# A change to a kernel

A Trainium2 kernel in raw Bass. Each change is traced through the code before it is run; then its result is given, and at the end why.

## The inputs

From the reference program:

~~~python
kernel_name = 'mk_decoder_preln_d1_seqx_r4_b5a06d'
~~~

The reference program's inputs, by name, type and shape:

~~~text
x: float32 [8, 256, 512]
ctx_1024: float32 [8, 256, 256]
fside_BxSx2_0: float32 [8, 256, 2]
L0_attn_wqkv: float32 [1536, 512]
L0_attn_wg: float32 [512, 512]
L0_attn_wo: float32 [512, 512]
L0_attn_gn_weight: float32 [8]
L0_attn_gn_bias: float32 [8]
L0_xattn_Wq: float32 [512, 512]
L0_xattn_Wkv: float32 [256, 1024]
L0_xattn_Wout: float32 [512, 512]
L0_xattn_bout: float32 [512]
L0_ffn_gate_w: float32 [8, 512]
L0_ffn_expert_fc1: float32 [8, 352, 512]
L0_ffn_expert_fc2: float32 [8, 352, 512]
L0_ffn_expert_proj: float32 [8, 512, 352]
L0_ffn_shared_fc1: float32 [1408, 512]
L0_ffn_shared_fc2: float32 [1408, 512]
L0_ffn_shared_proj: float32 [512, 1408]
L0_ffn_shared_gate_w: float32 [1, 512]
~~~

## The kernel

This version passes the check below. Parts that the changes do not touch are left out, as marked.

~~~python
from contextlib import ExitStack
import concourse.bass as bass
import numpy as np
from concourse import mybir
FP32 = mybir.dt.float32
FP32R = mybir.dt.float32r
FP16 = mybir.dt.float16
BF16 = mybir.dt.bfloat16
I32 = mybir.dt.int32
ALU = mybir.AluOpType
ACT = mybir.ActivationFunctionType
AX = mybir.AxisListType
P = 128
B, S, C = 8, 256, 512
# ... lines 15 to 19 left out
XH, XD, CTXW = 32, 16, 256
CKT = CTXW // P
E, FE, FS = 8, 352, 1408
SLOTS = (2 * NT * P + E - 1 + E * (P - 1)) // P
def as_f32(ap):
    return ap.bitcast(FP32)
# ... lines 26 to 31 left out
    def __init__(self, engine, sem, per=0, turn=0, base=0):
        self.engine, self.sem, self.per, self.turn, self.base, self.n = engine, sem, per, turn, base, 0
    def step(self, instruction):
        instruction.then_inc(self.sem, 1)
        self.n += 1
        self.engine.wait_ge(self.sem, self.turn * self.per + (self.base + self.n))
class First:
    def __init__(self, nc):
        def sb(stack, name, shape, dt=FP32):
            return stack.enter_context(nc.sbuf_tensor("a_first_" + name, shape, dt))
        with ExitStack() as view:
            self.xh, self.xl = (sb(view, k, [P, KT, S], FP32R) for k in ("xh", "xl"))
            self.ch, self.cl = (sb(view, k, [P, CKT, S], FP32R) for k in ("ch", "cl"))
            self.craw = sb(view, "craw", [P, CKT, S])
            ac, hi, bs = sb(view, "ac", [P, 2, 2, S]), sb(view, "hi", [P, 2, 2, S], FP32R), sb(view, "bs", [P, 2, 2, S])
        with ExitStack() as view:
            sb(view, "under_lo", [P, 2 * KT * S + 3 * CKT * S + 2 * 4 * S])
# ... lines 49 to 54 stand in the diff
            for which, packed in enumerate(packs):
                sp.dma_start(as_f32(packed[64 * e:64 * e + 3 * XD + 2, 4 * f:4 * f + 4, :]), pack_dram[g, which, :, at, f // 2, :])\
                    .then_inc(self.chunk_in[f], 16)
def retention(nc, X, slots, first, packs, table, x_dram, wa_dram, decay_dram, rot_dram, gn_dram, blk_dram, ident, ident_dram,
              wb_dram, ctx_dram, pos_dram, freq_dram, pack_dram, zero_dram, row_tables):
    TWO_PI = 2.0 * np.pi
    held = []
    with ExitStack() as mem:
        def sb(name, shape, dt=FP32):
            return mem.enter_context(nc.sbuf_tensor("a_" + name, shape, dt))
        def sem(name):
# ... lines 66 to 71 stand in the diff
        decay = sb("decay", [P, RH, 384])
        rot = sb("rot", [P, TB, 2, 2, ROT])
# ... lines 74 to 80 left out
        var, rstd, spare = sb("var", [P, TB]), sb("rstd", [P, TB]), sb("spare", [P, 1])
        two, power = sb("two", [P, 1]), sb("power", [P, 1])
# ... lines 83 to 89 stand in the diff
        ac0, hi0, bs0, lo0 = zip(first.kset, qset)
        xh, xl = sb("xh", [P, KT, S], FP32R), sb("xl", [P, KT, S], FP32R)
# ... lines 92 to 94 left out
        graw = sb("graw", [P, KT, S])
# ... lines 96 to 103 left out
        d, mish = u, n
        y, z = gc, u
        turns = gc[:, 0:1, :].rearrange("p o (k n) -> p (o k) n", k=2)
        def pb(name, shape):
            return mem.enter_context(nc.psum_tensor("a_" + name, shape, FP32))
        tp = pb("tp", [P, KT, S])
        gemm = pb("gemm", [P, 2, C])
        sc = pb("sc", [P, 2, 512])
# ... lines 112 to 118 stand in the diff
        raw_in = [sem("raw_in%d" % k) for k in range(NPIECE)]
        wh_done, wl_done = sem("wh_done"), sem("wl_done")
# ... lines 121 to 130 left out
        gc_done, u_done, n_done, d_done, mish_done = (sem(k) for k in ("gc_done", "u_done", "n_done", "d_done", "mish_done"))
# ... lines 132 to 134 left out
        pos_in, fix_out, filled, next_in = sem("pos_in"), sem("fix_out"), sem("filled"), [sem("next_in0"), sem("next_in1")]
        ang_done, csr_done, tab_mm, tab_read, next_done = (sem(k) for k in ("ang_done", "csr_done", "tab_mm", "tab_read", "next_done"))
# ... lines 137 to 140 left out
        def _(sp):
            def piece(n):
                c, cols = part(n)
                sp.dma_start(raw[:, c % 2, cols], wa_dram[c, :, cols]).then_inc(raw_in[n], 16)
# ... lines 145 to 164 left out
            for which in range(2):
                for g in range(B):
                    sp.dma_start(pack_dram[g, which, 3 * XD:3 * XD + 2, :, :, :].rearrange("r h c (a s) -> (r h c a) s", a=TB),
                                 fix[:, which, :]).then_inc(fix_out, 16)
# ... lines 169 to 171 left out
            sp.wait_ge(wl_done, NPIECE)
            for n in range(2):
# ... lines 174 to 179 stand in the diff
                for split, done, terms in ((hi0, rh0_done, ((0, 2), (0, 1))[which]), (lo0, rl0_done, ((1,), (2,))[which])):
                    sp.wait_ge(done, n + 1)
# ... lines 182 to 194 stand in the diff
            def transpose_x(b, first):
                pe.wait_ge(xn_done, b + 1)
                if not first:
# ... lines 198 to 202 left out
            def gemm_chunk(b, c, first, ks=range(KT)):
                if 0 in ks and (not first or c >= 2):
# ... lines 205 to 293 left out
            def turn_table(g):
                if g == 0:
                    pe.wait_ge(csr_done, 1)
                    pe.wait_ge(xl_done, B + 1)
                if g >= 2:
                    pe.wait_ge(tab_read, g - 1)
                for k in range(2):
                    for t in range(TB):
                        last = nc.tensor.transpose(tp[:, g % 2 * 2 + k, t * P:(t + 1) * P], csr[:, k, g * TB + t, :], ident[:, :])
                last.then_inc(tab_mm, 1)
            def first_k(n):
                pe.wait_ge(added, (B - 2) * 2 + 2 + n)
                if n == 0:
                    pe.wait_ge(next_low, 1)
                    pe.wait_ge(cl0_done, 1)
# ... lines 309 to 313 left out
                last.then_inc(kq_mm, 1)
            def first_q(n):
                pe.wait_ge(kq_read, n + 1)
                if n == 0:
                    pe.wait_ge(next_low, 2)
                for r in range(2):
                    for m in range(KT):
                        o = m * C + (2 * r + n) * P
                        last = matmul3(nc, gemm[:, n, r * S:(r + 1) * S], (qwh[:, o:o + P], qwl[:, o:o + P]),
                                       (first.xh[:, m, :], first.xl[:, m, :]), m == 0, m == KT - 1)
                last.then_inc(kq_mm, 1)
# ... lines 325 to 345 left out
            def last_body(b):
                output(b - 1)
                for p in range(KT):
                    if p + 1 < KT:
# ... lines 350 to 369 stand in the diff
            pe.wait_ge(xl_done, 1)
# ... lines 371 to 387 left out
        def _(dve):
# ... lines 389 to 399 left out
            def normalize(b):
# ... lines 401 to 403 left out
                for t in range(TB):
                    last = nc.vector.tensor_scalar(xn[:, t, :], tile_at(b, t), mv[:, t, 0:1], rstd[:, t:t + 1],
                                                   ALU.subtract, ALU.mult)
                last.then_inc(xn_done, 1)
            def x_low(b, high=xh, low=xl):
                dve.wait_ge(xh_done, b + 1)
                nc.vector.tensor_tensor(low[:, :, :], tp[:, :, :], as_f32(high[:, :, :]), ALU.subtract).then_inc(xl_done, 1)
            def first_take(which, n):
# ... lines 412 to 418 stand in the diff
                    last = nc.vector.tensor_tensor(dst[:, :, n, :], src, angle, ALU.mult)
                last.then_inc(kq_read, 1)
            def rotate(c, gb, first=False):
                dve.wait_ge(gemm_act, gb * 8 + c + 1)
                if not first or c:
# ... lines 424 to 449 left out
            def decayed(b, p):
                dve.wait_ge(sc_done, b * 4 + p + 1)
                dve.wait_ge(ret_done, b * 4 + p + 1)
                nc.vector.tensor_tensor(sd[:, p % 2, :, :], sc[:, :, 0:384], decay[:, 2 * p:2 * p + 2, :], ALU.mult)\
                    .then_inc(sd_done, 1)
            def reciprocals(pieces):
                for piece in pieces:
                    half = d[:, piece // 2, piece % 2 * P:(piece % 2 + 1) * P]
                    last = nc.vector.reciprocal(half, half)
                return last
# ... lines 460 to 485 left out
            def gate_products(own):
                own.step(nc.vector.tensor_tensor(n[:, :, :], n[:, :, :], d[:, :, :], ALU.mult))
                nc.vector.tensor_tensor(mish[:, :, :], n[:, :, :], graw[:, :, :], ALU.mult).then_inc(mish_done, 1)
# ... lines 489 to 500 left out
            def body(b, lead, base):
# ... lines 502 to 531 left out
                dve.wait_ge(mish_done, b + 1)
# ... lines 533 to 538 left out
            def last_body(b, base):
                own = Chain(dve, dve_own, 0, b, base)
                x_low(B, first.xh, first.xl)
                decayed(b, 0)
# ... lines 543 to 545 left out
                decayed(b, 1)
                dve.wait_ge(d_done, b + 1)
# ... lines 548 to 576 stand in the diff
            nc.vector.memset(gm[:, :, :], 0.0).then_inc(added, 1)
            own = Chain(dve, dve_own)
# ... lines 579 to 597 left out
            def low_piece(n):
                c, cols = part(n)
                dve.wait_ge(wh_done, n + 1)
                nc.vector.tensor_tensor(wl[c][:, cols], raw[:, c % 2, cols], as_f32(wh[c][:, cols]), ALU.subtract).then_inc(wl_done, 1)
# ... lines 602 to 626 left out
        def _(act):
# ... lines 628 to 653 left out
            def first_high(which, n):
                act.wait_ge(summed0, 2 * which + n + 1)
                nc.scalar.copy(hi0[which][:, :, n, :], ac0[which][:, :, n, :]).then_inc(rh0_done, 1)
            def body(b):
                act.wait_ge(tx_done, b + 2)
                nc.scalar.copy(xh[:, :, :], tp[:, :, :]).then_inc(xh_done, 1)
# ... lines 660 to 672 left out
                act.wait_ge(mish_done, b + 1)
# ... lines 674 to 676 left out
                nc.scalar.copy(zh[:, :, :], z[:, :, :]).then_inc(zh_done, 1)
                chunk_out(7, b + 1)
            def last_body(b):
                act.wait_ge(tx_done, B + 1)
                nc.scalar.copy(first.xh[:, :, :], tp[:, :, :]).then_inc(xh_done, 1)
                act.wait_ge(ctx0_in, 16)
                nc.scalar.copy(first.ch[:, :, :], first.craw[:, :, :]).then_inc(ch0_done, 1)
# ... lines 684 to 691 left out
                def table_out(a, z):
                    for g in range(a, z):
# ... lines 694 to 705 stand in the diff
                    nc.scalar.copy(zh[:, m, :], z[:, m, :]).then_inc(zh_done, 1)
                first_high(1, 1)
            def high_piece(n):
                c, cols = part(n)
                act.wait_ge(raw_in[n], 16)
                nc.scalar.copy(wh[c][:, cols], raw[:, c % 2, cols]).then_inc(wh_done, 1)
            high_piece(0)
            act.wait_ge(tx_done, 1)
            nc.scalar.copy(xh[:, :, :], tp[:, :, :]).then_inc(xh_done, 1)
# ... lines 715 to 734 left out
        def _(pool):
# ... lines 736 to 750 left out
            def first_sum(which, n):
                pool.wait_ge(kq_read, 2 * which + n + 1)
                ac, bs = ac0[which], bs0[which]
                nc.gpsimd.tensor_tensor(ac[:, 0, n, :], ac[:, 0, n, :], bs[:, 1, n, :], ALU.subtract)
                nc.gpsimd.tensor_tensor(ac[:, 1, n, :], bs[:, 0, n, :], ac[:, 1, n, :], ALU.add).then_inc(summed0, 1)
            def first_low(which, n):
                pool.wait_ge(rh0_done, 2 * which + n + 1)
                nc.gpsimd.tensor_tensor(lo0[which][:, :, n, :], ac0[which][:, :, n, :], as_f32(hi0[which][:, :, n, :]), ALU.subtract)\
                    .then_inc(rl0_done, 1)
            def body(b):
# ... lines 761 to 769 left out
                nc.gpsimd.tensor_tensor(zl[:, :, :], z[:, :, :], as_f32(zh[:, :, :]), ALU.subtract).then_inc(zl_done, 1)
            def last_body(b):
# ... lines 772 to 781 stand in the diff
                    first_low(1, n)
# ... lines 783 to 799 left out
def cross_attention(nc, X, Wa, Wb, first, csT, wb_dram, ctx_dram, bout_dram, pack_dram, ident, held, final, lead, ws_dram, gate_dram, const_dram, tri_dram):
    VW = 32
    HP = XH // 2
    with ExitStack() as mem:
        def sb(name, shape, dt=FP32):
            return mem.enter_context(nc.sbuf_tensor("b_" + name, shape, dt))
        def sem(name):
            return nc.alloc_semaphore("b_" + name)
# ... lines 808 to 811 left out
        ch, cl = sb("ch", [P, CKT, S], FP32R), sb("cl", [P, CKT, S], FP32R)
        xl = sb("xl", [P, KT, S], FP32R)
        craw = sb("craw", [P, CKT, S])
        pf = sb("pf", [P, 8, TB * S])
        vp = sb("vp", [P, TB * XH, VW])
# ... lines 817 to 820 left out
        ac = sb("ac", [P, 2, 2, S])
        with nc.sbuf_tensor("b_bs", [P, 2, 2, S], FP32) as bs:
            pass
        lo = sb("lo", [P, 2, 2, S], FP32R)
        hi = sb("hi", [P, 2, 2, S], FP32R)
# ... lines 826 to 835 left out
        raw = sb("raw", [P, 2048])
        def pb(name, shape):
            return mem.enter_context(nc.psum_tensor("b_" + name, shape, FP32))
        rt = pb("rt", [P, 4, 512])
# ... lines 840 to 846 stand in the diff
        ready, chunk_in = sem("ready"), first.chunk_in
        var_done, rstd_done, xn_done = sem("var_done"), sem("rstd_done"), sem("xn_done")
        ch_done, cl_done, fvar_done, frstd_done = sem("ch_done"), sem("cl_done"), sem("fvar_done"), sem("frstd_done")
# ... lines 850 to 901 left out
        def fresh(g):
            return isinstance(g, int) and g <= 0
        def second(g):
            return isinstance(g, int) and g == 1
# ... lines 906 to 913 stand in the diff
                for split, done, out, terms in ((hi, rh_done, hi_out, ((0, 2), (0, 1))[which]), (lo, rl_done, lo_out, ((1,), (2,))[which])):
                    sp.wait_ge(done, g * 4 + (n - 3))
                    sp.sem_inc(ready, 1)
                    for x in terms:
                        sp.dma_start(pack_dram[g, which, x * XD:(x + 1) * XD, :, c, :].rearrange("(r i) h s -> (i h) r s", r=2),
                                     as_f32(split[:, :, c, :])).then_inc(out[c], 16)
            def chunk(g, f):
                c = f // 2
                if f % 2 == 0 and not fresh(g):
                    sp.wait_ge(hi_out[c], g * 64)
# ... lines 924 to 930 stand in the diff
                    sp.wait_ge(st_mm, (g - 1) * HP + (4 * f + 4))
                first.load_chunk(sp, (kT, qT), pack_dram, g, f)
            def maxima(g, k):
                sp.wait_ge(mt_done, g * 4 + (k + 1))
                for c in range(2):
                    for e in range(2):
                        row = 64 * e + 48 + c
                        sp.dma_start(as_f32(qT[row:row + 1, 4 * k:4 * k + 4, :]),
                                     as_f32(mT[8 * c + e:8 * c + e + 7:2, k % 2, :])).then_inc(m_moved[k % 2], 16)
            def lead_loads():
                over(sp)
                sp.dma_start(lead.wraw[0][:, 1, :], ws_dram[0, :, :]).then_inc(lead.raw_in[0], 16)
                sp.dma_start(lead.graw[:, :, :], gate_dram).then_inc(lead.const_in, 16)
                sp.dma_start(lead.const[:, :], const_dram).then_inc(lead.const_in, 16)
                sp.dma_start(lead.tri[:, :], tri_dram).then_inc(lead.const_in, 16)
                sp.dma_start(lead.wraw[1][:, 1, :], ws_dram[1, :, :]).then_inc(lead.raw_in[1], 16)
            def body(b, live):
# ... lines 948 to 958 stand in the diff
                            if not fresh(b + d):
                                rotated_out(b + d, n)
                    for f in range(4):
                        for d in due(i, live, 4 * f - 4):
# ... lines 963 to 969 stand in the diff
        def _(pe):
            def rows(g, p):
# ... lines 972 to 974 left out
                for t in range(TB):
                    for e in range(2):
                        r = slice(64 * e, 64 * e + 3 * XD + 2)
# ... lines 978 to 1012 left out
            def use(g, what, n, parts):
# ... lines 1014 to 1025 left out
                elif what == "k":
                    if 0 in parts:
                        pe.wait_ge(cl_done, g)
# ... lines 1029 to 1063 left out
            def lead_turn(t):
# ... lines 1065 to 1071 left out
                    last = nc.tensor.transpose(gm[:, t % 2, m * P:(m + 1) * P], lead.xn[0][:, t, m * P:(m + 1) * P], ident[:, :])
# ... lines 1073 to 1078 stand in the diff
                        logits(b + d, p)
# ... lines 1080 to 1086 left out
                    if isinstance(b, int) and b == B and 4 <= i < 8:
                        lead_turn(i - 4)
                    if isinstance(b, int) and b == B and i == 10:
# ... lines 1090 to 1097 stand in the diff
                                use(b + d, what, n, parts)
            bodies(pe, body)
        @block.vector
        def _(dve):
# ... lines 1102 to 1116 left out
            def take(g, what, n):
                bank = BANK[what, n]
                src = gm[:, bank, :]
                a = slice(n % 2 * P, (n % 2 + 1) * P)
                if what in ("x", "o"):
                    high, low, done, ahead = (xh, xl, xh_done, 1) if what == "x" else (ah, al, ah_done, 0)
                    dve.wait_ge(done, g * 2 + (n + 1 - 2 * ahead))
                    nc.vector.tensor_tensor(low[:, :, a], src.rearrange("p (m s) -> p m s", s=P), as_f32(high[:, :, a]), ALU.subtract)\
                        .then_inc(gm_read[bank], 1)
                elif what in ("k", "q"):
                    dve.wait_ge(gm_mm[bank], uses(g, what, n))
                    if not (second(g) and what == "k"):
                        dve.wait_ge(lo_out[n], g * 32 + (-32 if what == "k" else -16))
                    for k, dst in enumerate((ac, bs)):
                        angle = csT[:, k, bass.ts(g, S)].rearrange("p (o s) -> p o s", o=1).to_broadcast([P, 2, S])
                        last = nc.vector.tensor_tensor(dst[:, :, n, :], src.rearrange("p (r s) -> p r s", s=S), angle, ALU.mult)
                    last.then_inc(gm_read[bank], 1)
                elif what == "w":
                    dve.wait_ge(gm_mm[bank], uses(g, what, n))
                    dve.wait_ge(bias_added, g + 1)
                    tile = X[:, g * TB + n, :]
                    nc.vector.tensor_tensor(tile, src, tile, ALU.add).then_inc(gm_read[bank], 1)
# ... lines 1139 to 1141 left out
                                        in_=rt[:, 0:2, :].rearrange("p e (t s) -> p e t s", s=S), op=ALU.max, axis=AX.X).then_inc(mx_done, 1)
            def negate(g, k, own):
                dve.wait_ge(mx_done, g * HP + (4 * k + 5))
                part = mx[:, :, 8 * k:8 * k + 8]
                if fresh(g) and k == 0:
                    dve.wait_ge(presets, 4)
                else:
                    dve.wait_ge(mt_mm, g * 4 + k)
                own.step(nc.vector.tensor_scalar(nm[:, :, 0:8].bitcast(FP32R), part, -1.0, None, ALU.mult))
                nc.vector.scalar_tensor_tensor(out=nm[:, :, 8:16], in0=part, scalar=-1.0, in1=nm[:, :, 0:8],
                                               op0=ALU.mult, op1=ALU.subtract).then_inc(nm_done, 1)
            def group(g, q, own):
# ... lines 1154 to 1156 left out
                own.step(nc.vector.reciprocal(rs[:, :], src[:, :, XD]))
                dst = attn[:, :, 64 * q:64 * q + 64].rearrange("p t (h d) -> p t h d", h=4)
                nc.vector.tensor_tensor(dst, src[:, :, 0:XD].rearrange("p (t h) d -> p t h d", t=TB),
                                        rs[:, :].rearrange("p (t h o) -> p t h o", t=TB, o=1).to_broadcast([P, TB, 4, XD]),
# ... lines 1161 to 1225 left out
            def lead_low(t):
                dve.wait_ge(lead.xh_done, t + 1)
                at = slice(t * P, (t + 1) * P)
                nc.vector.tensor_tensor(lead.xl[0][:, :, at], gm[:, t % 2, :].rearrange("p (m s) -> p m s", s=P),
                                        as_f32(lead.xh[0][:, :, at]), ALU.subtract).then_inc(lead.xl_done, 1)
            def low_weights():
                dve.wait_ge(wh_done, 1)
                nc.vector.tensor_tensor(wl[:, 2, :], raw[:, :], as_f32(wh[:, 2, :]), ALU.subtract).then_inc(wl_done, 1)
# ... lines 1234 to 1236 left out
        def _(act):
            def take(g, what, n):
                bank = BANK[what, n]
                src = gm[:, bank, :]
                a = slice(n % 2 * P, (n % 2 + 1) * P)
                if what in ("x", "o", "v"):
                    act.wait_ge(gm_mm[bank], uses(g, what, n))
                if what == "x":
                    if n == 0 and not (isinstance(g, int) and g < 3):
                        for t in range(TB):
                            act.wait_ge(gm_mm[BANK["w", t]], uses(g - 3, "w", t))
                    nc.scalar.copy(xh[:, :, a], src.rearrange("p (m s) -> p m s", s=P)).then_inc(xh_done, 1)
                elif what == "o":
                    if n == 0 and not (isinstance(g, int) and g + 2 >= B):
                        for c in range(2):
                            act.wait_ge(gm_mm[BANK["q", c]], uses(g + 2, "q", c))
                    nc.scalar.copy(ah[:, :, a], src.rearrange("p (m s) -> p m s", s=P)).then_inc(ah_done, 1)
                elif what == "v":
                    if not fresh(g):
                        act.wait_ge(v_read, g)
# ... lines 1257 to 1263 stand in the diff
                    act.wait_ge(hi_out[n % 2], g * 64 + (-32 if n >= 2 else -64))
                nc.scalar.copy(hi[:, :, n % 2, :], ac[:, :, n % 2, :]).then_inc(rh_done, 1)
            def maxima_out(g, k):
                act.wait_ge(mt_mm, g * 4 + (k + 1))
                if not (fresh(g) and k < 2):
                    act.wait_ge(m_moved[k % 2], g * 128 + k // 2 * 64)
                nc.scalar.copy(mT[:, k % 2, :], av[0:32, S:2 * S]).then_inc(mt_done, 1)
            def values_out(g, q):
                act.wait_ge(av_done, g * 8 + (q + 3))
                nc.scalar.copy(at[:, q % 2, :], av[:, 0:S]).then_inc(at_done, 1)
            def exponentials(g, p):
# ... lines 1275 to 1278 left out
                nc.scalar.activation(pf[:, s:s + 2, :], rt[:, 2:4, :], ACT.Exp, scale=XD ** -0.5, bias=zero[:, :]).then_inc(e_done, 1)
# ... lines 1280 to 1284 left out
            def lead_high(t):
                act.wait_ge(lead.tx_done, t + 1)
                nc.scalar.copy(lead.xh[0][:, :, t * P:(t + 1) * P], gm[:, t % 2, :].rearrange("p (m s) -> p m s", s=P))\
                    .then_inc(lead.xh_done, 1)
            def body(b, live):
                for i in range(T):
                    if isinstance(b, int) and b == 0:
# ... lines 1292 to 1299 stand in the diff
                        if 5 <= i < 9:
                            lead_high(i - 5)
                        if i == 0:
                            act.wait_ge(lead.const_in, 48)
                            nc.scalar.copy(lead.gwh[:, :, :], lead.graw[:, :, :]).then_inc(lead.gwh_done, 1)
                    for step, what, n in ENDS:
                        for d in due(i, live, step + 1):
                            if not (fresh(b + d) and step < 0):
                                take(b + d, what, n)
# ... lines 1309 to 1322 left out
            act.wait_ge(presets, 2)
            bodies(act, body)
        @block.gpsimd
        def _(pool):
# ... lines 1327 to 1329 left out
            def final_root(g):
                pool.wait_ge(fvar_done, g + 1)
                nc.gpsimd.tensor_tensor(frstd[:, bass.ts(g, TB)], fvar[:, bass.ts(g, TB)], power[:, :].to_broadcast([P, TB]), ALU.pow)\
# ... lines 1333 to 1339 stand in the diff
                c = n % 2
                nc.gpsimd.tensor_tensor(ac[:, 0, c, :], ac[:, 0, c, :], bs[:, 1, c, :], ALU.subtract)
                nc.gpsimd.tensor_tensor(ac[:, 1, c, :], bs[:, 0, c, :], ac[:, 1, c, :], ALU.add).then_inc(summed, 1)
            def low_rows(g, n):
                pool.wait_ge(rh_done, g * 4 + (n - 3))
                c = n % 2
                nc.gpsimd.tensor_tensor(lo[:, :, c, :], ac[:, :, c, :], as_f32(hi[:, :, c, :]), ALU.subtract).then_inc(rl_done, 1)
            def copy_values(g):
# ... lines 1348 to 1351 left out
                nc.gpsimd.tensor_tensor(vp[:, :, 0:XD], vn[:, :, :].rearrange("p t (h d) -> p (t h) d", d=XD),
                                        zero[:, :].rearrange("p (a b) -> p a b", b=1).to_broadcast([P, TB * XH, XD]), ALU.add).then_inc(v_read, 1)
            def add_bias(g):
                if not fresh(g):
                    pool.wait_ge(xn_done, g)
                pool.wait_ge(bout_in, 16)
# ... lines 1358 to 1361 left out
            def lead_split(k):
                pool.wait_ge(lead.raw_in[k], 16)
# ... lines 1364 to 1366 left out
                nc.gpsimd.tensor_tensor(w_k[:, 1, :], raw_k[:, 1, :], as_f32(w_k[:, 0, :]), ALU.subtract).then_inc(lead.w_done, 1)
            def body(b, live):
                for i in range(T):
                    if isinstance(b, int) and b == B and i == 0:
                        pool.wait_ge(nm_done, 4 * B)
                        lead_split(0)
                        pool.wait_ge(lead.gwh_done, 1)
                        nc.gpsimd.tensor_tensor(lead.gwl[:, :, :], lead.graw[:, :, :], as_f32(lead.gwh[:, :, :]), ALU.subtract)\
                            .then_inc(lead.gwl_done, 1)
                        lead_split(1)
                    for d in due(i, live, -16):
                        if not fresh(b + d):
                            low_context(b + d)
                    for d in due(i, live, -15):
                        if not fresh(b + d):
                            root(b + d)
                    if not (isinstance(b, int) and b > B):
                        for d in due(i, live, 38):
                            final_root(b + d)
                    for n, step in enumerate(SUMS):
                        for d in due(i, live, step + 1):
                            if not fresh(b + d):
                                low_rows(b + d, n)
                        for d in due(i, live, step):
                            if not fresh(b + d):
# ... lines 1392 to 1394 left out
                    for d in due(i, live, 9):
                        copy_values(b + d)
            nc.gpsimd.memset(power[:, :], -0.5).then_inc(presets, 1)
            nc.gpsimd.memset(zero[:, :], 0.0).then_inc(presets, 1)
            nc.gpsimd.memset(vp[:, :, :], 0.0).then_inc(presets, 1)
            nc.gpsimd.memset(nm[:, :, :], 0.0).then_inc(presets, 1)
            pool.wait_ge(presets, 4)
            nc.gpsimd.memset(vp[:, :, XD:XD + 1], 1.0).then_inc(presets, 1)
            pool.sem_inc(e_done, 1)
            pool.sem_inc(av_done, 2)
            pool.sem_inc(attn_done, 1)
            nc.clear_and_free_semaphores(held)
            bodies(pool, body)
class Lead:
    def __init__(self, nc):
        def sb(stack, name, shape, dt=FP32):
            return stack.enter_context(nc.sbuf_tensor("c_" + name, shape, dt))
        with ExitStack() as view:
            self.w = [sb(view, "w%d" % k, [P, 2, 3 * C], FP32R) for k in range(2)]
            self.graw = sb(view, "graw", [P, KT, P])
# ... lines 1415 to 1426 left out
            sb(view, "first", [P, NT, C])
# ... lines 1428 to 1430 left out
            sb(view, "gap", [P, KT * P * 2])
# ... lines 1432 to 1434 left out
        self.raw_in = [nc.alloc_semaphore("c_raw_in%d" % k) for k in range(3)]
        (self.const_in, self.high_done, self.w_done, self.gwh_done, self.gwl_done, self.shift_done, self.xn_done,
         self.tx_done, self.xh_done, self.xl_done) = (
            nc.alloc_semaphore("c_" + k) for k in ("const_in", "high_done", "w_done", "gwh_done", "gwl_done", "shift_done", "xn_done",
                                                   "tx_done", "xh_done", "xl_done"))
def feed_forward(nc, X, final, row_tables, lead, ws_dram, we_dram, ident, out_dram):
    G = NT // 4
# ... lines 1442 to 1444 left out
    NOW = STEPS - 2 * G
    UP = 2 * KT * FE
    PJ = 3 * C
    EW = UP + PJ
# ... lines 1449 to 1452 left out
    with ExitStack() as mem:
        def sb(name, shape, dt=FP32, stack=mem):
            return stack.enter_context(nc.sbuf_tensor("c_" + name, shape, dt))
        def pb(name, shape, stack=mem):
            return stack.enter_context(nc.psum_tensor("c_" + name, shape, FP32))
        def sem(name):
            return nc.alloc_semaphore("c_" + name)
# ... lines 1460 to 1511 left out
        raw_in, high_done, w_done, gwl_done = lead.raw_in, lead.high_done, lead.w_done, lead.gwl_done
        const_in, stored = lead.const_in, sem("stored")
        own_sem, presets = sem("dve_own"), sem("presets")
# ... lines 1515 to 1534 left out
        def held_raw(n):
            g, second = (n - NOW) % G, (n - NOW) // G
            return wraw[0][:, g // 2, g % 2 * C:(g % 2 + 1) * C] if second else keep[:, g, :]
        def held_low(n):
            g, second = (n - NOW) % G, (n - NOW) // G
# ... lines 1540 to 1553 left out
        def _(sp):
# ... lines 1555 to 1579 left out
        def _(pool):
# ... lines 1581 to 1593 left out
            def expert(e):
                k = (e + 2) % RING
                pool.wait_ge(ew_in[e % RING], 16 * (e // RING + 1))
                for part, (lo, hi) in enumerate(((0, UP), (UP, EW))):
                    high = ring[:, k * 2 * EW + lo:k * 2 * EW + hi]
                    low = ring[:, k * 2 * EW + EW + lo:k * 2 * EW + EW + hi]
                    raw = eraw[:, k, EW + lo:EW + hi]
# ... lines 1601 to 1650 left out
        def _(dve):
# ... lines 1652 to 1846 left out
        def _(act):
# ... lines 1848 to 1944 left out
        def _(pe):
# ... lines 1946 to 2161 left out
def decoder_layer(nc, ins, out_dram):
    with ExitStack() as mem:
# ... lines 2164 to 2169 left out
        with ExitStack() as attn:
            table = attn.enter_context(nc.sbuf_tensor("table", [P, 2, NT * P], FP32))
            Wa = attn.enter_context(nc.sbuf_tensor("weights_a", [P, 6, 2048], FP32R))
            first = First(nc)
            Wb = attn.enter_context(nc.sbuf_tensor("weights_b", [P, 4, 2048], FP32R))
            packs = [Wb[:, 2 * n:2 * n + 2, :].rearrange("p a (m s) -> p (a m) s", s=S) for n in (1, 0)]
# ... lines 2176 to 2195 left out
~~~

## The check

Each version is built for the chip and then run in the instruction-level simulator with its race detector on. The run must end, and the outputs must be finite and agree with the reference within bounds. A version can fail by a data race, a semaphore race, a deadlock, NaN or inf, wrong values, a read of memory that it has not written, or a refusal by the build. The simulator fills memory that was never written with NaN and refuses most reads of bytes that still belong to an earlier tile. The race detector takes semaphore waits and drains, with what follows from them, as order. Queue order serves between TensorE's matmuls and transposes, except in the row-tile case below; on another engine it does not order a compute instruction's write after an earlier compute instruction's read, whatever the distance. It also counts as data races, when nothing orders them, two engines on one PSUM bank and 32-partition quadrant, reads included; two matmuls from different row tiles of one tiling mode into one bank and quadrant; and two Pool instructions in which different Q7 cores both read or both write the same 16 partitions, the cores being counted from each operand's start partition. A wait on an engine's compute instruction covers its earlier compute instructions. Most reads of SBUF or PSUM bytes last written under another tensor's name are refused, padding included.

## Change 1, to the kernel above

~~~diff
--- before.py
+++ after.py
@@ -49,6 +49,7 @@
             lo = sb(view, "lo", [P, 2, 2, S], FP32R)
         self.kset = [ac, hi, bs, lo]
         self.chunk_in = [nc.alloc_semaphore("b_chunk_in%d" % f) for f in range(4)]
+        self.ctx_in, self.last_out = nc.alloc_semaphore("b_ctx_in"), nc.alloc_semaphore("b_last_out")
     def load_chunk(self, sp, packs, pack_dram, g, f):
         for e in range(2):
             at = slice(f % 2 * 8 + e, f % 2 * 8 + 8, 2)
@@ -66,6 +67,8 @@
             held.append(nc.alloc_semaphore("a_" + name))
             return held[-1]
         raw = table
+        with nc.sbuf_tensor("a_q_hi", [P, 2, 2, S], FP32R) as q_hi:
+            pass
         qT, kT = sb("qT", [P, KT, S]), sb("kT", [P, KT, S])
         wh, wl = [slots[k] for k in (0, 3, 6, 8, 2)], [slots[k] for k in (1, 4, 7, 9, 5)]
         qwh, kvh, qwl, kvl = (slots[k] for k in (0, 1, 3, 4))
@@ -83,7 +86,8 @@
         with nc.sbuf_tensor("a_csr", [P, 2, NT, P], FP32) as csr:
             pass
         with ExitStack() as view:
-            qset = [view.enter_context(nc.sbuf_tensor("a_q_" + k, [P, 2, 2, S], dt)) for k, dt in (("ac", FP32), ("hi", FP32R), ("bs", FP32))]
+            q_ac, _, q_bs = [view.enter_context(nc.sbuf_tensor("a_q_" + k, [P, 2, 2, S], FP32)) for k in ("ac", "gap", "bs")]
+            qset = [q_ac, q_hi, q_bs]
         with ExitStack() as view:
             view.enter_context(nc.sbuf_tensor("a_q_under_lo", [P, 4, 2, S], FP32))
             qset.append(view.enter_context(nc.sbuf_tensor("a_q_lo", [P, 2, 2, S], FP32R)))
@@ -112,7 +116,7 @@
         rt = pb("rt", [P, KT, S])
         ctx0_in, ch0_done, cl0_done = sem("ctx0_in"), sem("ch0_done"), sem("cl0_done")
         next_low, kq_mm, kq_read = sem("next_low"), sem("kq_mm"), sem("kq_read")
-        summed0, rh0_done, rl0_done, out0 = sem("summed0"), sem("rh0_done"), sem("rl0_done"), [sem("out0%d" % n) for n in range(3)]
+        summed0, rh0_done, rl0_done, out0 = sem("summed0"), sem("rh0_done"), sem("rl0_done"), [sem("out0%d" % n) for n in range(2)] + [first.last_out]
         NPIECE = 6
         x_in = [sem("x_in%d" % k) for k in range(3)]
         ident_in, rot_in, const_in = sem("ident_in"), sem("rot_in"), sem("const_in")
@@ -174,6 +178,8 @@
                 sp.dma_start(raw[:, n, :], wb_dram[1 - n, :, :]).then_inc(next_in[n], 16)
             sp.wait_ge(gemm_done, 8 * B)
             sp.dma_start(first.craw[:, :, :], ctx_dram[0, :, :, :]).then_inc(ctx0_in, 16)
+            sp.wait_ge(cl0_done, 1)
+            sp.dma_start(first.craw[:, :, :], ctx_dram[1, :, :, :]).then_inc(first.ctx_in, 16)
             for n in range(4):
                 which, c = n // 2, n % 2
                 landed = out0[max(n - 1, 0)]
@@ -182,13 +188,13 @@
                     for x in terms:
                         sp.dma_start(pack_dram[0, which, x * XD:(x + 1) * XD, :, c, :].rearrange("(r i) h s -> (i h) r s", r=2),
                                      as_f32(split[which][:, :, c, :])).then_inc(landed, 16)
-            sp.wait_ge(fix_out, 32 * B)
-            sp.wait_ge(kq_mm, 4)
-            sp.wait_ge(out0[0], 96)
-            sp.wait_ge(out0[1], 48)
-            for f in range(2):
-                first.load_chunk(sp, packs, pack_dram, 0, f)
-            sp.wait_ge(out0[2], 48)
+                if n == 2:
+                    sp.wait_ge(fix_out, 32 * B)
+                    sp.wait_ge(kq_mm, 4)
+                    sp.wait_ge(out0[0], 96)
+                    sp.wait_ge(out0[1], 48)
+                    first.load_chunk(sp, packs, pack_dram, 0, 0)
+            first.load_chunk(sp, packs, pack_dram, 0, 1)
             sp.wait_ge(filled, 32 * SLOTS)
         @block.tensor
         def _(pe):
@@ -350,20 +356,19 @@
                         scores(b, p + 1)
                     if p < 2:
                         first_k(p)
-                    if p == 2:
-                        turn_table(0)
-                        turn_table(1)
+                    if 1 <= p < 3:
+                        turn_table(p - 1)
                     ret(b, p)
                 turn_table(2)
                 turn_table(3)
                 pe.wait_ge(gst_done, b + 1)
                 nc.tensor.matmul(sc[:, 0, 0:2 * KT], blk[:, :], gm[:, :, :], start=True, stop=True).then_inc(gmm_done, 1)
+                first_q(0)
                 turn_table(4)
                 turn_table(5)
-                first_q(0)
+                first_q(1)
                 turn_table(6)
                 turn_table(7)
-                first_q(1)
                 last_output(b)
             pe.wait_ge(ident_in, 16)
             transpose_x(0, True)
@@ -412,7 +417,7 @@
                 dve.wait_ge(kq_mm, 2 * which + n + 1)
                 dve.wait_ge(tab_read, 1)
                 if which:
-                    dve.wait_ge(tab_mm, B)
+                    dve.wait_ge(tab_mm, 4)
                 src = gemm[:, n, :].rearrange("p (r s) -> p r s", s=S)
                 for k, dst in enumerate((ac0[which], bs0[which])):
                     angle = table[:, k, 0:S].rearrange("p (o s) -> p o s", o=1).to_broadcast([P, 2, S])
@@ -548,29 +553,29 @@
                 reciprocals((0, 1))
                 decayed(b, 2)
                 reciprocals((2, 3, 4))
-                decayed(b, 3)
-                reciprocals((5, 6))
-                own.step(reciprocals((7,)))
                 group_stats(b, 1, 0)
                 group_stats(b, 1, 1)
+                decayed(b, 3)
+                first_take(0, 0)
                 group_stats(b, 3, 2)
                 own.step(group_stats(b, 3, 3))
                 group_sums(own)
-                first_take(0, 0)
+                first_take(0, 1)
                 variances(own, b)
-                first_take(0, 1)
+                own.step(reciprocals((5, 6, 7)))
                 coefficients(own, b)
+                own.step(nc.vector.tensor_tensor(n[:, :, :], n[:, :, :], d[:, :, :], ALU.mult))
                 first_take(1, 0)
-                gate_products(own)
+                nc.vector.tensor_tensor(mish[:, :, :], n[:, :, :], graw[:, :, :], ALU.mult).then_inc(mish_done, 1)
                 dve.wait_ge(y_done, b + 2)
                 dve.wait_ge(mish_done, b + 1)
                 halves = (slice(0, 2), slice(2, 4))
                 for m in halves:
                     nc.vector.tensor_tensor(z[:, m, :], y[:, m, :], mish[:, m, :], ALU.mult).then_inc(z_done, 1)
-                first_take(1, 1)
                 for half, m in enumerate(halves):
                     dve.wait_ge(zh_done, b + 1 + half)
                     nc.vector.tensor_tensor(zl[:, m, :], z[:, m, :], as_f32(zh[:, m, :]), ALU.subtract).then_inc(zl_done, 1)
+                first_take(1, 1)
                 add_output(b)
             nc.vector.memset(gst[:, :, :], 0.0).then_inc(sd_done, 1)
             nc.vector.memset(gmv[:, :, :], 0.0).then_inc(gmm_read, 1)
@@ -694,12 +699,14 @@
                         act.wait_ge(tab_mm, g + 1)
                         nc.scalar.copy(table[:, :, g * S:(g + 1) * S], tp[:, g % 2 * 2:g % 2 * 2 + 2, :]).then_inc(tab_read, 1)
                 act.wait_ge(next_low, 2)
-                table_out(0, 6)
+                table_out(0, 2)
+                first_high(0, 0)
+                table_out(2, 4)
+                first_high(0, 1)
                 normed(b)
-                first_high(0, 0)
-                first_high(0, 1)
+                table_out(4, 6)
+                first_high(1, 0)
                 table_out(6, B)
-                first_high(1, 0)
                 act.wait_ge(added, b * 2 + 1)
                 for half, m in enumerate((slice(0, 2), slice(2, 4))):
                     act.wait_ge(z_done, b + 1 + half)
@@ -772,10 +779,10 @@
                 pool.wait_ge(ch0_done, 1)
                 nc.gpsimd.tensor_tensor(first.cl[:, :, :], first.craw[:, :, :], as_f32(first.ch[:, :, :]), ALU.subtract).then_inc(cl0_done, 1)
                 denominators(b)
+                first_sum(0, 0)
+                first_low(0, 0)
                 group_root(b)
-                first_sum(0, 0)
                 first_sum(0, 1)
-                first_low(0, 0)
                 first_low(0, 1)
                 for n in range(2):
                     first_sum(1, n)
@@ -840,7 +847,7 @@
         av = pb("av", [P, 512])
         nat = pb("nat", [P, 512])
         gm = pb("gm", [P, 2, 512])
-        raw_in, bout_in, ctx_in = sem("raw_in"), sem("bout_in"), sem("ctx_in")
+        raw_in, bout_in, ctx_in = sem("raw_in"), sem("bout_in"), first.ctx_in
         presets, dve_own = sem("presets"), sem("dve_own")
         wh_done, wl_done = sem("wh_done"), sem("wl_done")
         hi_out, lo_out = [sem("hi_out0"), sem("hi_out1")], [sem("lo_out0"), sem("lo_out1")]
@@ -906,8 +913,7 @@
         @block.sync
         def _(sp):
             def context(g):
-                if not second(g):
-                    sp.wait_ge(cl_done, g - 1)
+                sp.wait_ge(cl_done, g - 1)
                 sp.dma_start(craw[:, :, :], ctx_dram[g, :, :, :]).then_inc(ctx_in, 16)
             def rotated_out(g, n):
                 which, c = n // 2, n % 2
@@ -924,7 +930,10 @@
                     sp.sem_inc(ready, 1)
                     sp.wait_ge(lo_out[c], g * 32)
                     sp.sem_inc(ready, 1)
+                if fresh(g) and f == 3:
+                    sp.wait_ge(cl_done, 1)
                 if fresh(g) and f == 2:
+                    sp.wait_ge(first.last_out, 48)
                     for n in range(2):
                         sp.wait_ge(gm_read[BANK["v", n]], uses(0, "v", n))
                 if not fresh(g):
@@ -948,11 +957,13 @@
                 for i in range(T):
                     if isinstance(b, int) and b == B - 1 and i == 1:
                         lead_loads()
+                    if isinstance(b, int) and b == 0 and i == 3:
+                        sp.dma_start(raw[:, :], wb_dram[2, :, :]).then_inc(raw_in, 16)
                     for k in range(4):
                         for d in due(i, live, 4 * k + 5):
                             maxima(b + d, k)
                     for d in due(i, live, -14):
-                        if not (isinstance(b, int) and b + d + 1 >= B):
+                        if not (isinstance(b, int) and (b + d + 1 >= B or b + d == 0)):
                             context(b + (d + 1))
                     for n, step in enumerate(SUMS):
                         for d in due(i, live, step + 2):
@@ -963,7 +974,6 @@
                             if f >= 2 or not fresh(b + d):
                                 chunk(b + d, f)
             sp.dma_start(bout[:, :], bout_dram).then_inc(bout_in, 16)
-            sp.dma_start(raw[:, :], wb_dram[2, :, :]).then_inc(raw_in, 16)
             bodies(sp, body)
             sp.wait_ge(ctx_in, 16 * B)
         @block.tensor
@@ -1073,6 +1083,9 @@
                 last.then_inc(lead.tx_done, 1)
             def body(b, live):
                 for i in range(T):
+                    if isinstance(b, int) and b == 0 and i == 0:
+                        for n in range(2):
+                            use(0, "v", n, (0, 1))
                     for d, p in pairs(i, live, 0):
                         rows(b + d, p)
                     for d, p in pairs(i, live, LAGS):
@@ -1090,8 +1103,6 @@
                         pe.wait_ge(lead.xl_done, 4)
                     for d, q in quads(i, live, LAGV):
                         values(b + d, q)
-                    if isinstance(b, int) and b == 0 and i < 2:
-                        use(0, "v", i, (0, 1))
                     for step, what, n, parts in PLAN:
                         for d in due(i, live, step):
                             if not (fresh(b + d) and step < 0):
@@ -1257,7 +1268,8 @@
                     nc.scalar.copy(vn[:, n, :], src).then_inc(gm_read[bank], 1)
             def high_context(g):
                 act.wait_ge(ctx_in, g * 16)
-                nc.scalar.copy(ch[:, :, :], craw[:, :, :]).then_inc(ch_done, 1)
+                landed = first.craw if second(g) else craw
+                nc.scalar.copy(ch[:, :, :], landed[:, :, :]).then_inc(ch_done, 1)
             def high_rows(g, n):
                 act.wait_ge(summed, g * 4 + (n - 3))
                 if not (second(g) and n < 2):
@@ -1292,8 +1304,9 @@
                         if i == 9:
                             act.wait_ge(raw_in, 16)
                             nc.scalar.copy(wh[:, 2, :], raw[:, :]).then_inc(wh_done, 1)
-                        if 1 <= i < 3:
-                            take(0, "v", i - 1)
+                        if i == 1:
+                            for n in range(2):
+                                take(0, "v", n)
                     if isinstance(b, int) and b == B:
                         if 1 <= i < 5:
                             lead_normal(i - 1)
@@ -1333,7 +1346,8 @@
                     .then_inc(frstd_done, 1)
             def low_context(g):
                 pool.wait_ge(ch_done, g)
-                nc.gpsimd.tensor_tensor(cl[:, :, :], craw[:, :, :], as_f32(ch[:, :, :]), ALU.subtract).then_inc(cl_done, 1)
+                landed = first.craw if second(g) else craw
+                nc.gpsimd.tensor_tensor(cl[:, :, :], landed[:, :, :], as_f32(ch[:, :, :]), ALU.subtract).then_inc(cl_done, 1)
             def sum_rows(g, n):
                 use = ROTATED[n]
                 pool.wait_ge(gm_read[BANK[use]], uses(g, *use))
~~~

### Trace

1. Hunks in order.
 - `First`: new semaphores `ctx_in`, `last_out`.
 - `a_q_hi` moves from the csr area onto `qT`'s address; a `gap` fills its old place.
 - `out0[2]` becomes `first.last_out`.
 - SP in `retention`: early load of `ctx_dram[1]` into `first.craw`; chunk 0 loaded after n=2; the wait `out0[2]` 48 goes.
 - PE: `turn_table(0)` at p=1; `first_q(0)` before turn 4, `first_q(1)` before turn 6.
 - DVE: `tab_mm` wait 8 becomes 4; `last_body` reordered.
 - ACT and Pool `last_body` reordered.
 - `cross_attention`: `ctx_in` shared; `context` loses its guard; chunk 3 waits `cl_done`, chunk 2 waits `last_out`; `raw` load moves to b=0, i=3; context(1) skipped; PE and ACT do both v uses together; `high_context`/`low_context` read `first.craw` for g=1.

2. Does relaxing `tab_mm` to 4 let DVE overwrite live csr bytes? csr is [P,2,16,128] fp32: k=0 in 0-8 KiB, k=1 in 8-16 KiB, 512 bytes a tile. `turn_table(g)` reads 1 KiB at g KiB and 1 KiB at 8+g KiB. After four turns, 0-4 and 8-12 KiB are dead. q_ac is 0-4 KiB, gap 4-8, q_bs 8-12; q_lo sits behind an 8 KiB `under_lo`, so also at 8-12. Turns 4-7 read 4-8 and 12-16 KiB only, which is why `hi` had to leave. This closes exactly.

3. Is q_hi safe on `qT`? `[P,2,2,S]` and `[P,KT,S]` are both 4 KiB and start at the same place. ACT writes it in `first_high(1,n)` after `summed0` 3, which follows `kq_read` 3, which follows `kq_mm` 3 from `first_q(0)`. PE issues that after every `scores` of the last body, and the Trainium skill (TensorE) says matmuls complete in program order. The last qT reads are therefore covered. Pool and the DMA read only the half just written under that name.

4. Is lo over bs safe? `first_low(w,n)` waits `rh0_done`, ACT waits `summed0`, so the sum has read `bs[n]` before `lo[n]` is written. The early `first_low(0,0)` touches half 0 while `first_take(0,1)` writes half 1. Disjoint.

5. Do the reorderings deadlock? Trace: PE `first_k(0)`, then `turn_table(0)` at p=1 and `turn_table(1)` at p=2, neither needing `tab_read`. ACT `table_out(0,2)` gives `tab_read` 2. DVE, after `decayed(b,3)`, runs `first_take(0,0)` with `kq_mm` 1 and `tab_read` 1. Pool sums, ACT `first_high(0,0)`, Pool `first_low(0,0)`. PE does ret(3), turns 2 and 3 (`tab_read` 1 and 2), then waits `gst_done`, which DVE supplies in `group_sums`. `first_take(0,1)` and `variances` release Pool's `group_root`, then `first_sum(0,1)`, then ACT `first_high(0,1)` and `normed`. `first_q(0)` needs `kq_read` 1; turn 4 needs `tab_read` 3, given by `table_out(2,4)` before `first_high(0,1)`. `first_q(1)` needs `kq_read` 2. Turn 6 needs `tab_read` 5, after `normed`, which needs only `coefficients`; ACT's `first_high(1,0)` needs `first_take(1,0)`, fed by `first_q(0)`. Turns 6 and 7 feed `table_out(6,B)`. No cycle appears. `csr_done`'s producer is left out.

6. DVE chain: steps were reciprocals, stats, sums, variances, coefficients, product. They are the same number now, with the reciprocal step later. `own.step(reciprocals((5, 6, 7)))` waits on the last, covering 0-4 as well, before `n*d`; the `n*d` step is waited on before `mish`. Values are unchanged.

7. `first_take(1,1)` now follows the zl writes, so a `zl_done` wait no longer covers its read of `gemm[:, 1]`. Does `last_output` write that bank without a `kq_read` wait? Its lines are left out, so this stays a residual risk.

8. Early chunk 0: kT is Wb bytes 16-32 KiB, qT 0-16 KiB, 4 KiB a chunk. First's layout over Wb: xh 0-4, xl 4-8, ch 8-10, cl 10-12, craw 12-14, ac 14-18, hi 18-22, bs/lo 22-26 KiB. Chunk 0 hits xh (freed by `kq_mm` 4) and ac/hi (freed by `out0[0]` 96 = 2×3 DMAs×16). Its DRAM source is c=0: K from n=0, Q from n=2 by `out0[1]` 48, plus `fix_out`. All are waited. Chunk 1 hits xl and hi/lo under the same waits. Chunks 2 and 3 read c=1, including n=3, and chunk 2 waits `last_out` 48 on SP before either. Closed.

9. `first.craw` reload: SP waits `cl0_done`, which follows `ch0_done`; both readers have finished. In the next phase ACT waits `ctx_in` 16, and Pool waits `ch_done` 1. qT chunk 3 (12-16 KiB) would overwrite craw, and `if fresh(g) and f == 3: sp.wait_ge(cl_done, 1)` guards it. That chunk is at step 8, while `low_context(1)` is at step -16 and needs only `ctx_in`; T is unprinted, but nothing there depends on chunk 3 on the printed lines.

10. `ctx_in` total: one 16 moved out of the loop, one context skipped, so the final `16 * B` wait holds as it did. context(2) waits `cl_done` 1, after the only waiter at 16. `ctx_in` and `last_out` are not in `held`, so `clear_and_free_semaphores` does not clear them while DMAs are pending.

11. With the 48 wait gone from `retention`, can b_ tensors overwrite q_hi/q_lo half n=1 while the DMA still reads them? SP waits `last_out` at b=0, i=4 and issues `maxima(0,0)` at i=5. The moved maxima are rows of qT used by the logits, so pf, at and attn follow the wait if those logits take `m_moved` (their lines are left out). Written earlier without that order are, among others, Pool's memsets of vp and nm, `bout`, ch/cl of g=1, and `raw` at i=3. q_hi occupies the first 4 KiB of the a_ area, where the b_ tensors of left-out lines 808-811 lie; q_lo starts past 28 KiB plus unseen sizes, near pf or vp. Addresses cannot be formed, so no overlap is shown.

12. Both v uses at i=0: does PE block on a bank held until ACT's i=1? SP waits on both `BANK["v", n]`, and gm has two banks; `BANK` is left out. With one bank each, neither waits on the other. `raw_in` at i=9 follows SP's i=3 issue.

13. Weighing: the byte arithmetic in csr, Wb and qT closes exactly, and each moved wait has a replacement. The riskiest access is the n=3 DMA read of q_hi/q_lo crossing the phase end; `sp.wait_ge(first.last_out, 48)` closes it for its DRAM readers and, with `m_moved`, probably for the late tensors. A data race with an early b_ write is the main alternative. The forecast is a pass, with moderate confidence.

Verdict before the run: it passes the check (chance of passing: 62 in 100).

### Result

The version failed with a data race.

~~~text
RaceCondition: Single-core race (core 0)
WRITE(b_vp) without proper synchronization with prior op READ(a_q_lo) that updates b_last_out to 48, but this WRITE only waited on b_last_out >= 0. The prior op is SDMA packets on HWDGE queue of SP (qSPDynamicHW) engines 0,1,2,3,4,5,6,7,8,9,10,11,12,13,14,15 (#129 on engine 0).
Prior Instruction I-200 :  SP DMACopy wait:S[a_rl0_done]>=4 out=[dt.float32@b_pack_set+672000:[[512, 128], [65536, 2], [1, 256]]] in=[dt.float32@a_q_lo_set+256:[[1024, 128], [512, 2], [1, 256]]] queue=qSPDynamicHW mode=Copy oob_is_err=True cce_op=AluOpType.bypass single_packet=False ant_dge_precooked=True  update:S[b_last_out]+=16
Current Instruction I-5837 :  PL Memset out=[dt.float32@b_vp_set:[[2048, 128], [1, 2048]]] mode=Const constant=0  update:S[b_presets]++1
~~~

## Trying a fix

Step 11 located it: Pool's memset of `b_vp` (I-5837) waits for nothing on `b_last_out`, while I-200 still reads `a_q_lo` and raises that semaphore to 48. Its other early writers share the gap. Waits must precede Pool, DVE and SP writes; ACT inherits Pool's through `presets`.

~~~diff
--- before.py
+++ after.py
@@ -934,5 +934,4 @@
                     sp.wait_ge(cl_done, 1)
                 if fresh(g) and f == 2:
-                    sp.wait_ge(first.last_out, 48)
                     for n in range(2):
                         sp.wait_ge(gm_read[BANK["v", n]], uses(0, "v", n))
@@ -974,4 +973,5 @@
                             if f >= 2 or not fresh(b + d):
                                 chunk(b + d, f)
+            sp.wait_ge(first.last_out, 48)
             sp.dma_start(bout[:, :], bout_dram).then_inc(bout_in, 16)
             bodies(sp, body)
@@ -1111,4 +1111,5 @@
         @block.vector
         def _(dve):
+            dve.wait_ge(first.last_out, 48)
             def bn_first(g):
                 nc.vector.bn_stats(out=st[:, 0, :], in_=X[:, g * TB, :])
@@ -1409,4 +1410,5 @@
                     for d in due(i, live, 9):
                         copy_values(b + d)
+            pool.wait_ge(first.last_out, 48)
             nc.gpsimd.memset(power[:, :], -0.5).then_inc(presets, 1)
             nc.gpsimd.memset(zero[:, :], 0.0).then_inc(presets, 1)
~~~

The three n=3 DMAs give exactly 48 and are issued before the phase, so none of the three waits can close a cycle. Pool, DVE and SP then write only after those reads, and ACT follows through `presets` 2. The SP wait still precedes chunks 2 and 3. What remains is a second fault the first hid, such as another moved access in left-out lines or the semaphore clearing. Chance of passing: 80 in 100.

The patched version passed the check.

The run confirms that the added order is enough for the check; it was not run on a chip. "Its other early writers share the gap" and "Waits must precede Pool, DVE and SP writes" say too much: the message names only Pool's write. The DVE wait guesses at left-out lines, and no hunk was run alone. The fault is cured with more order than shown necessary: Pool, DVE and SP, and ACT from its `presets` wait, give up overlap with the last DMAs.

## Why change 1 failed

The deciding rule is the checker's: between a DMA's read and an engine's write, only waits and drains, with what follows from them, give order. Before the change, `sp.wait_ge(out0[2], 48)` near the end of SP's stream in `retention` held SP until the last reads of `hi0`/`lo0` had finished. What carries that order from SP to Pool at the end of the phase is not in the printed lines. In change 1 Pool's memset of `b_vp` can start while those reads are still open.

A chip could be harmed: the Trainium skill (DMA) says only the full semaphore count shows completion, so a late read could send zeros to `pack_dram`.

The trace in hindsight. Step 11 reached the place and put the right question, but it treated the unformed addresses as "no overlap is shown". Step 13 went further, saying that `last_out` 48 "closes it for its DRAM readers and, with `m_moved`, probably for the late tensors", which leaves the memset uncovered. Its sentence that "each moved wait has a replacement" is false: nothing replaced the deleted wait for Pool's first writes.

The removed line was the evidence. `sp.wait_ge(out0[2], 48)` had no DRAM reader of c=1 to protect inside `retention`, so its work was for what follows the phase: the reuse of this SBUF, the clearing of `out0[2]` itself with `held`, and the c=1 reads of chunks 2 and 3. Its replacement in change 1 serves those reads but orders nothing on Pool, unless Pool waits on something that SP does after it. The patched version puts a wait on Pool itself, ahead of all five of its preset memsets.

Step 10 also notes that leaving `last_out` out of `held` keeps it from being cleared "while DMAs are pending". That holds for the semaphore, but it says nothing about the buffers.

To carry over. When a wait for DMA reads is moved from the end of one phase into the next, look in the next phase for every engine's first writes to the reused SBUF, preset memsets included, and ask which wait on that engine follows the DMA's full count.
